# A change to a kernel

A Trainium2 kernel in Tile for eight cores. Each change is traced through the code before it is run; then its result is given, and at the end why.

## The inputs

From the reference program:

~~~python
kernel_name = 'mk_vit_tower_d1_tok_img768_r4_cad461'
~~~

The reference program's inputs, by name, type and shape, before any split over the cores:

~~~text
x: bfloat16 [64, 3, 96, 96]
L0_tok_ln1_g: bfloat16 [768]
L0_tok_ln1_b: bfloat16 [768]
L0_tok_W_lin: bfloat16 [768, 192]
L0_tok_b_lin: bfloat16 [192]
L0_tok_ln2_g: bfloat16 [192]
L0_tok_ln2_b: bfloat16 [192]
L0_tok_pos_embedding: bfloat16 [1, 37, 192]
L0_tok_cls_token: bfloat16 [1, 1, 192]
L0_attn_Wq: bfloat16 [192, 512]
L0_attn_Wk: bfloat16 [192, 512]
L0_attn_Wv: bfloat16 [192, 768]
L0_attn_Wrk: bfloat16 [32, 512]
L0_attn_r_w_bias: bfloat16 [8, 64]
L0_attn_r_r_bias: bfloat16 [8, 64]
L0_attn_Wo: bfloat16 [768, 192]
L0_attn_bo: bfloat16 [192]
L0_ffn_Wg: bfloat16 [192, 8]
L0_ffn_W1: bfloat16 [8, 192, 768]
L0_ffn_b1: bfloat16 [8, 768]
L0_ffn_W2: bfloat16 [8, 768, 192]
L0_ffn_b2: bfloat16 [8, 192]
~~~

## The kernel

This version passes the check below. Parts that the changes do not touch are left out, as marked.

~~~python
import numpy as np
import concourse.bass as bass
from concourse import mybir
f32 = mybir.dt.float32
bf16 = mybir.dt.bfloat16
u32 = mybir.dt.uint32
i32 = mybir.dt.int32
f16 = mybir.dt.float16
Act = mybir.ActivationFunctionType
Alu = mybir.AluOpType
AX = mybir.AxisListType
NB, T, D = 8, 37, 192
NT = NB * T
GRP = [(0, 3), (3, 3), (6, 2)]
CAP = int(1.25 * 64 * T * 2 / 8)
NREL = 2 * T - 1
ND = 1
NS = 8 - ND
def input_shard_spec():
    return {"x": (("core_a", "core_b", "hbm"), None, None, None)}
def _consts():
    import ml_dtypes
# ... lines 23 to 36 left out
    pos = np.arange(-T + 1, T, dtype=np.float32)
# ... lines 38 to 48 left out
def kernel(tc, ins, outs):
# ... lines 50 to 55 left out
    RP = 8 * NREL
    rd = nc.dram_tensor("rel_scratch", [4, 128, RP], bf16)
    hd = nc.dram_tensor("h2_scratch", [NT, D], f32)
    nc.scalar.preload_act_table_set("natural_log_exp_and_others")
    from contextlib import ExitStack
    with ExitStack() as es:
        cp = es.enter_context(tc.sbuf_pool(name="cp", bufs=1))
        wk = es.enter_context(tc.sbuf_pool(name="wk", bufs=2))
        sm = es.enter_context(tc.sbuf_pool(name="sm", bufs=3))
# ... lines 65 to 70 left out
        def pmid(shape, dt, name):
            return pm_.tile(shape, dt, name=name)
        def persist(shape, dt, name):
            return cp.tile(shape, dt, name=name)
        def mmt(shape, name, dt=f32):
            return pp.tile(shape, dt, name=name, tag="mm", bufs=7)
        XN = [pa.tile([48, 1536], bf16, name=f"xn{c}") for c in range(3)]
        XW = [pa.tile([48, 6, 256], bf16, name=f"xw{c}") for c in range(3)]
        Wf = pa.tile([128, 2, 3, D], bf16, name="wlin")
# ... lines 80 to 82 left out
        ROWS = persist([42, D], bf16, "rows")
# ... lines 84 to 95 left out
        def xload(c, eng):
            base = x[0:1]
            eng.dma_start(out=XN[c][:], in_=bass.AP(base.tensor, base.offset + c * 9216, [[27648, NB], [1536, 6], [1, 1536]]))
# ... lines 99 to 125 left out
        MF = tc.manual_schedule(engines={mybir.EngineType.PE, mybir.EngineType.Activation, mybir.EngineType.DVE})
        MF.__enter__()
        ones = persist([128, 128], bf16, "ones")
# ... lines 129 to 133 left out
        XT = pa.tile([128, 6, NB, T], bf16, name="xtok")
        X2 = pa.tile([128, 6, NB, T], bf16, name="xsq")
        hnT = [pmid([96, 2, nb, 64], bf16, f"hnT{g}") for g, (b0, nb) in enumerate(GRP)]
        Q2 = [pmid([128, 4, nb, 64], bf16, f"q2{g}") for g, (b0, nb) in enumerate(GRP)]
        KZ = [pmid([128, 4, nb, 2, T], bf16, f"kz{g}") for g, (b0, nb) in enumerate(GRP)]
        rkZ = pmid([128, 4, 2, NREL], bf16, "rkz")
        RK = [pmid([128, 8, T], bf16, f"rk{j}") for j in range(4)]
        PP = [pmid([128, 8, 64], bf16, f"pp{j}") for j in range(4)]
        PL = persist([128, 3, 9], f32, "pl")
        xT = persist([97, 2, NT], bf16, "xT")
        GW = pa.tile([128, 6, D + 1], bf16, name="gw")
        nc.vector.memset(XT[:, :, :, 0:1], 0.0)
        nc.vector.memset(X2[:, :, :, 0:1], 0.0)
        pwarm = pp.tile([128, 512], f32, name="warm", tag="warm", bufs=1)
        def warm(k):
            for _ in range(k):
                nc.tensor.matmul(pwarm[:], lhsT=ones[:], rhs=wz[:], start=True, stop=True)
# ... lines 151 to 154 left out
        XP = []
        def xw_(c):
            nc.vector.tensor_copy(XW[c][:].rearrange("p w (a q) -> p w a q", q=16), XN[c][:].rearrange("p (a w q) -> p w a q", w=6, q=16))
        def xt_(c):
            pt = mmt([128, 12, 48], "ps_xt", bf16)
            for hh in range(2):
                for w in range(6):
                    nc.tensor.transpose(pt[:, hh * 6 + w, :], XW[c][:, w, hh * 128:hh * 128 + 128], identb[:48, :48])
            XP.append(pt)
        def xe_(c, hh, eng):
            dst = XT[:, 2 * c + hh, :, 1:T].rearrange("p b (h w) -> p b h w", w=6)
            eng(dst, XP[c][:, hh * 6:hh * 6 + 6, :].rearrange("p w (b h) -> p b h w", h=6))
        def x2_(c):
            nc.vector.tensor_tensor(out=X2[:, 2 * c:2 * c + 2], in0=XT[:, 2 * c:2 * c + 2], in1=XT[:, 2 * c:2 * c + 2], op=Alu.mult)
        def gw_(c):
            nc.vector.tensor_scalar(out=GW[:, 2 * c, 0:D], in0=Wf[:, 0, c], scalar1=Glf[:, 0, c:c + 1], scalar2=None, op0=Alu.mult)
            nc.scalar.activation(GW[:, 2 * c + 1, 0:D], Wf[:, 1, c], Act.Copy, scale=Glf[:, 1, c:c + 1])
        VC, SC = nc.vector.tensor_copy, nc.scalar.copy
# ... lines 173 to 199 left out
        identf = persist([128, 128], f32, "identf")
# ... lines 201 to 205 left out
        WgF = persist([96, 2, 8], f32, "wgf")
# ... lines 207 to 213 left out
        iota = persist([128, NT], f32, "iota")
        nc.gpsimd.iota(iota[:], pattern=[[1, NT]], base=0, channel_multiplier=0, allow_small_or_imprecise_dtypes=True)
        tri = [persist([128, NT], bf16, f"tri{g}") for g in range(3)]
        for g in range(3):
            nc.gpsimd.memset(tri[g][:], 1.0)
            nc.gpsimd.affine_select(out=tri[g][:], in_=tri[g][:], pattern=[[1, NT]], compare_op=Alu.is_gt, fill=0.0, base=-111 * g, channel_multiplier=-1)
        def rstd_of(var_ap, n, tag):
            l = sm.tile([128, 1], f32, name=f"ln_{tag}")
            nc.scalar.activation(l[:n], var_ap, Act.Ln, bias=epst[:n])
            yield
            r = sm.tile([128, 1], f32, name=f"rs_{tag}")
            ei = nc.scalar.activation(r[:n], l[:n], Act.Exp, scale=-0.5)
            if tag == "l4":
                e1s.append(ei)
            return r
        def heat(op, k=1):
            for _ in range(k):
                mm = nc.tensor.matmul(pwarm[:], lhsT=ones[:], rhs=wz[:], start=True, stop=True)
                tc.add_manual_dep(mm.ins, op.ins.name, mybir.DependencyInfo(mybir.DependencyClass.Sync, mybir.DependencyReason.DATA), reason="clock")
        def lnstats(src, n, tag):
            st = sm.tile([128, 6], f32, name=f"bs_{tag}")
            (heat if tag == 'l2' else (lambda o: None))(nc.vector.bn_stats(out=st[:n], in_=src))
            mv = sm.tile([128, 2], f32, name=f"mv_{tag}")
            yield
            nc.vector.bn_aggr(out=mv[:n], in_=st[:n])
            yield
            r = yield from rstd_of(mv[:n, 1:2], n, tag)
            return mv, r
# ... lines 242 to 244 left out
        V = [pmid([128, 768], bf16, f"v{j}") for j in range(4)]
        OT = [pmid([96, 8, nb * T], bf16, f"ot{g}") for g, (b0, nb) in enumerate(GRP)]
        RS = [pmid([128, 8, NREL], bf16, f"rs{j}") for j in range(4)]
# ... lines 248 to 250 left out
        PB = persist([111, D], f32, "pb")
        g2 = persist([111, D], f32, "g2")
        bo = persist([111, D], f32, "bo")
        def img(b):
            return (0, b) if b < 3 else (1, b - 3) if b < 6 else (2, b - 6)
        e1s = []
        def after(a, b):
            tc.add_manual_dep(a.ins, b.ins.name, mybir.DependencyInfo(mybir.DependencyClass.NoSync, mybir.DependencyReason.DATA), reason="order")
        def drive(gens):
            gens = list(gens)
            while gens:
                nxt = []
                for gen in gens:
                    try:
                        next(gen)
                        nxt.append(gen)
                    except StopIteration:
                        pass
                gens = nxt
        def delayed(gen, k):
            for _ in range(k):
                yield
            yield from gen
        def tables():
            ps = mmt([128, 4, NREL], "ps_rk")
            for m in range(4):
                nc.tensor.matmul(ps[:, m], lhsT=Wrk[:, m * 128:(m + 1) * 128], rhs=peb, start=True, stop=True)
            for c in range(2):
                nc.scalar.copy(rkZ[c * 64:c * 64 + 64, :, c, :], ps[c * 64:c * 64 + 64])
        def rows_s():
            ps = mmt([111, D], "ps_s")
            for j in range(6):
                nc.tensor.matmul(ps[:], lhsT=ones[:, 0:111], rhs=GW[:, j, 0:D], start=(j == 0), stop=(j == 5))
            nc.scalar.copy(s_bc[:], ps[:])
        def rows_c():
            ps = mmt([111, D], "ps_c")
            for j in range(6):
                nc.tensor.matmul(ps[:], lhsT=Bl[:, j % 2, j // 2:j // 2 + 1].broadcast_to([128, 111]), rhs=Wf[:, j % 2, j // 2], start=(j == 0), stop=False)
            nc.tensor.matmul(ps[:], lhsT=sel[3], rhs=ROWS[:], start=False, stop=True)
            nc.scalar.copy(c_bc[:], ps[:])
        def rows_b():
            for i, dst in enumerate((PB, g2, bo)):
                ps = mmt([111, D], "ps_row")
                nc.tensor.matmul(ps[:], lhsT=sel[i], rhs=ROWS[:], start=True, stop=True)
                nc.scalar.copy(dst[:], ps[:])
        def tok(g):
            b0, nb = GRP[g]
            n = nb * T
            ps = mmt([111, D + 4], "ps_tok")
            for j in range(6):
                nc.tensor.matmul(ps[:n, 0:D + 1], lhsT=XT[:, j, b0:b0 + nb].rearrange("p b t -> p (b t)"), rhs=GW[:, j], start=(j == 0), stop=(j == 5))
# ... lines 302 to 304 left out
            mq = sm.tile([128, 1], f32, name="mq1")
            nc.scalar.activation(mq[:n], ps[:n, D:D + 1], Act.Square, scale=1.0 / 768)
            yield
            vr = sm.tile([128, 1], f32, name="vr1")
            heat(nc.vector.scalar_tensor_tensor(out=vr[:n], in0=ps[:n, D + 2:D + 3], scalar=1.0 / 768, in1=mq[:n], op0=Alu.mult, op1=Alu.subtract))
            yield
            rs = yield from rstd_of(vr[:n], n, "l1")
            yield
            nm = sm.tile([128, 1], f32, name="nm1")
            nc.vector.scalar_tensor_tensor(out=nm[:n], in0=ps[:n, D:D + 1], scalar=-1.0 / 768, in1=rs[:n], op0=Alu.mult, op1=Alu.mult)
            yield
            t1 = wk.tile([111, D], f32, name="t1", bufs=3)
            heat(nc.vector.scalar_tensor_tensor(out=t1[:n], in0=s_bc[:n], scalar=nm[:n], in1=c_bc[:n], op0=Alu.mult, op1=Alu.add))
            yield
            y = wk.tile([111, D], f32, name="y", bufs=3)
# ... lines 320 to 322 left out
            yn = wk.tile([111, D], f32, name="yn")
            heat(nc.vector.scalar_tensor_tensor(out=yn[:n], in0=y[:n], scalar=mv[:n, 0:1], in1=g2[:n], op0=Alu.subtract, op1=Alu.mult))
            yield
            heat(nc.vector.scalar_tensor_tensor(out=h[g][:n], in0=yn[:n], scalar=rs[:n], in1=PB[:n], op0=Alu.mult, op1=Alu.add))
# ... lines 327 to 329 left out
            hn = wk.tile([111, D], bf16, name="hn")
            if g == 0:
                nb_ = sm.tile([128, 1], f32, name="nb_")
                nc.vector.scalar_tensor_tensor(out=nb_[:n], in0=mv[:n, 0:1], scalar=-1.0, in1=rs[:n], op0=Alu.mult, op1=Alu.mult)
                yield
                nc.scalar.activation(hn[:n], h[g][:n], Act.Identity, bias=nb_[:n], scale=rs[:n])
            else:
                nc.vector.tensor_scalar(out=hn[:n], in0=h[g][:n], scalar1=mv[:n, 0:1], scalar2=rs[:n], op0=Alu.subtract, op1=Alu.mult)
            yield
            pt = mmt([96, 2, 128], "ps_hT", bf16)
            for k in range(2):
                nc.tensor.transpose(pt[:, k, 0:n], hn[:n, k * 96:(k + 1) * 96], identb[:n, :n])
            nc.vector.tensor_copy(hnT[g][:, :, :, 0:T], pt[:, :, 0:n].rearrange("p k (b t) -> p k b t", t=T))
            if g == 0:
                yield
                tables()
        def q_(g, defer=False):
            b0, nb = GRP[g]
            n = nb * T
            ps = mmt([128, 4, n], "ps_q")
            for m in range(4):
                for k in range(2):
                    nc.tensor.matmul(ps[:, m], lhsT=Wq[:, k, m * 128:(m + 1) * 128], rhs=hnT[g][:, k, :, 0:T], start=(k == 0), stop=(k == 1))
            if defer:
                yield
            nc.vector.scalar_tensor_tensor(out=Q2[g][:, :, :, 0:T].rearrange("p m b t -> p (m b) t"), in0=ps[:].rearrange("p m (b t) -> p (m b) t", t=T), scalar=0.125, in1=rbf[:, 1, :].unsqueeze(2).broadcast_to([128, 4, n]), op0=Alu.mult, op1=Alu.add)
        def k_(g):
            b0, nb = GRP[g]
            n = nb * T
            ps = mmt([128, 4, n], "ps_k")
            for m in range(4):
                for k in range(2):
                    nc.tensor.matmul(ps[:, m], lhsT=Wk[:, k, m * 128:(m + 1) * 128], rhs=hnT[g][:, k, :, 0:T], start=(k == 0), stop=(k == 1))
            nc.scalar.copy(KZ[g][0:64, :, :, 0, :].rearrange("p m b t -> p (m b) t"), ps[0:64].rearrange("p m (b t) -> p (m b) t", t=T))
            nc.vector.tensor_copy(KZ[g][64:128, :, :, 1, :].rearrange("p m b t -> p (m b) t"), ps[64:128].rearrange("p m (b t) -> p (m b) t", t=T))
        def v_(j):
            hs2 = wk.tile([96, 2, 2, 64], bf16, name="hs2", bufs=4)
# ... lines 367 to 369 left out
            for u in range(2):
                ps = mmt([128, 384], "ps_v")
                for k in range(2):
                    nc.tensor.matmul(ps[:], lhsT=hs2[:, k].rearrange("p i t -> p (i t)"), rhs=Wv[:, k, u * 384:(u + 1) * 384], start=(k == 0), stop=(k == 1))
                if u == 0:
                    nc.vector.tensor_copy(V[j][:, 0:384], ps[:])
                else:
                    nc.scalar.copy(V[j][:, 384:768], ps[:])
        def rel(j):
            for u in range(2):
                ps = mmt([128, 2, 2, NREL], "ps_r")
                for i in range(2):
                    g, bi = img(2 * j + i)
# ... lines 383 to 387 left out
                if u == 0 or j == 1:
                    nc.scalar.copy(dst, srcp)
                else:
                    nc.vector.tensor_copy(dst, srcp)
            nc.sync.dma_start(out=rd[j], in_=RS[j][:].rearrange("p h r -> p (h r)"))
        def rel_back(j, half):
            for i in range(2):
                base = rd[j]
                if i != half:
                    continue
                sk = bass.AP(base.tensor, base.offset + 64 * i * RP + T - 1, [[RP - 1, T], [NREL, 8], [1, T]])
                last = (nc.sync, nc.scalar)[i].dma_start(out=RK[j][64 * i:64 * i + T], in_=sk)
            return last
# ... lines 401 to 410 left out
        MQ = tc.manual_schedule(engines={mybir.EngineType.PE, mybir.EngineType.Activation, mybir.EngineType.DVE})
# ... lines 412 to 441 left out
        S_ = [persist([111, 128, 8], bf16, f"S{g}") for g in range(3)]
        Sc = [persist([111, NS, 128], bf16, f"Sc{g}") for g in range(3)]
        iota8 = persist([111, 128, 8], f16, "iota8")
        NG = [nb * T for b0, nb in GRP]
        TS = [slice(b0 * T, b0 * T + nb * T) for b0, nb in GRP]
        def h2_(g):
            n = NG[g]
            nc.vector.tensor_tensor(out=h2[g][:n], in0=pwo[g][:n], in1=hb[g][:n], op=Alu.add)
            nc.sync.dma_start(out=hd[TS[g], :], in_=h2[g][:n])
        MV, RSD = [], []
        STT = {}
        def bs_(g):
            n = NG[g]
            st = sm.tile([128, 6], f32, name="bs_l4")
            nc.vector.bn_stats(out=st[:n], in_=h2[g][:n])
            STT[g] = st
        def mv_(g):
            n = NG[g]
            mv = sm.tile([128, 2], f32, name="mv_l4")
            nc.vector.bn_aggr(out=mv[:n], in_=STT[g][:n])
            MV.append(mv)
            l = sm.tile([128, 1], f32, name="ln_l4")
            nc.scalar.activation(l[:n], mv[:n, 1:2], Act.Ln, bias=epst[:n])
            r = sm.tile([128, 1], f32, name="rs_l4")
            e1s.append(nc.scalar.activation(r[:n], l[:n], Act.Exp, scale=-0.5))
            RSD.append(r)
        def st_(g):
            bs_(g)
            mv_(g)
        EN = {mybir.EngineType.PE, mybir.EngineType.Activation, mybir.EngineType.DVE, mybir.EngineType.Pool}
        MS = tc.manual_schedule(engines=EN)
        pwo = []
        def wo_(g):
            ps = mmt([111, D], "ps_wo")
            for hh in range(8):
                nc.tensor.matmul(ps[:NG[g]], lhsT=OT[g][:, hh, :], rhs=Wo[:, hh], start=(hh == 0), stop=(hh == 7))
            pwo.append(ps)
        Xf = []
        def xf_(g):
            n = NG[g]
            xf = wk.tile([111, D], f32, name="xf", bufs=3)
            nc.vector.tensor_scalar(out=xf[:n], in0=h2[g][:n], scalar1=MV[g][:n, 0:1], scalar2=RSD[g][:n], op0=Alu.subtract, op1=Alu.mult)
            Xf.append(xf)
        XTF = []
        def xT_(g, pt):
            n = NG[g]
            for k in range(2):
                nc.tensor.transpose(pt[:, k, 0:n], Xf[g][:n, k * 96:(k + 1) * 96], identf[:n, :n])
        def xTf_(g, pt, eng):
            n = NG[g]
            xTf = wk.tile([96, 2, 111], f32, name="xTf", bufs=3)
            eng(xTf[:, :, 0:n], pt[:, :, 0:n])
            nc.gpsimd.tensor_copy(xT[0:96, :, TS[g]], xTf[:, :, 0:n])
            XTF.append(xTf)
        SP_, SD, EX, RI, PTS = [], [], [], [], []
        def S_mm(j):
            S = mmt([128, 8, T], "S")
            for i in range(2):
                r = slice(64 * i, 64 * i + 64)
                g, bi = img(2 * j + i)
                for m in range(4):
                    o = S[r, 2 * m:2 * m + 2, :]
                    nc.tensor.matmul(o, lhsT=Q2[g][:, m, bi, :], rhs=KZ[g][:, m, bi], start=(m == 0), stop=False, skip_group_check=True)
                    nc.tensor.matmul(o, lhsT=dB[:, m:m + 1].broadcast_to([128, 64]), rhs=KZ[g][:, m, bi], start=False, stop=False, skip_group_check=True)
                nc.tensor.matmul(S[r], lhsT=identb[:, r], rhs=RK[j][:], start=False, stop=True, skip_group_check=True)
            SP_.append(S)
        def sd_(j):
            mx = sm.tile([128, 8], f32, name="mx")
            nc.vector.tensor_reduce(out=mx[:], in_=SP_[j][:], axis=AX.X, op=Alu.max)
            sd = wk.tile([128, 8, T], f32, name="sd")
            nc.vector.tensor_tensor(out=sd[:], in0=SP_[j][:], in1=mx[:].unsqueeze(2).broadcast_to([128, 8, T]), op=Alu.subtract)
            ex = wk.tile([128, 8, T], f32, name="ex")
            nc.scalar.activation(ex[:], sd[:], Act.Exp)
            EX.append(ex)
        def su_(j):
            su = sm.tile([128, 8], f32, name="su")
            nc.vector.tensor_reduce(out=su[:], in_=EX[j][:], axis=AX.X, op=Alu.add)
            ri = sm.tile([128, 8], f32, name="ri")
            nc.vector.reciprocal(ri[:], su[:])
            nc.gpsimd.tensor_tensor(out=PP[j][:, :, 0:T], in0=EX[j][:], in1=ri[:].unsqueeze(2).broadcast_to([128, 8, T]), op=Alu.mult)
        def tp_(j):
            pt = mmt([128, 8, 64], "ptp", bf16)
            for i in range(2):
                r = slice(64 * i, 64 * i + 64)
                for hh in range(8):
                    nc.tensor.transpose(pt[r, hh, :], PP[j][r, hh, :], identb[r, r])
            PT = wk.tile([128, 8, T], bf16, name="PT")
            nc.scalar.copy(PT[:], pt[:, :, 0:T])
            PTS.append(PT)
        PV = {}
        def pvm_(j):
            PV[j] = [mmt([96, 8, T], f"po{i}") for i in range(2)]
            for hh in range(8):
                for i in range(2):
                    nc.tensor.matmul(PV[j][i][:, hh], lhsT=V[j][64 * i:64 * i + T, hh * 96:(hh + 1) * 96], rhs=PTS[j][64 * i:64 * i + T, hh, :], start=True, stop=True)
        def pve_(j, i, eng):
            g, bi = img(2 * j + i)
            eng(OT[g][:, :, bi * T:(bi + 1) * T], PV[j][i][:])
        def dum(k):
            for _ in range(k):
                nc.tensor.matmul(pwarm[:], lhsT=ones[:], rhs=wz[:], start=True, stop=True)
        AC, DV = nc.scalar.copy, nc.vector.tensor_copy
        with tc.manual_schedule(engines=EN):
            nc.gpsimd.tensor_copy(iota8[:], iota1[0:111].unsqueeze(2).broadcast_to([111, 128, 8]))
            nc.gpsimd.memset(xgT[96:97], 1.0)
            for j in range(4):
                S_mm(j)
            dum(5)
            sd_(0)
            sd_(1)
            su_(0)
            sd_(2)
            tp_(0)
            su_(1)
            dum(2)
            sd_(3)
            pvm_(0)
            tp_(1)
            pve_(0, 0, AC)
            pve_(0, 1, AC)
            su_(2)
            dum(2)
            pvm_(1)
            su_(3)
            pve_(1, 0, DV)
            pve_(1, 1, DV)
            tp_(2)
            dum(2)
            tp_(3)
            pvm_(2)
            pve_(2, 0, AC)
            pve_(2, 1, DV)
            wo_(0)
            h2_(0)
            bs_(0)
            pvm_(3)
            pve_(3, 0, AC)
            mv_(0)
            pve_(3, 1, DV)
            wo_(1)
            pt0 = mmt([96, 2, 128], "ps_xT0")
            pt1 = mmt([96, 2, 128], "ps_xT1")
            wo_(2)
            h2_(1)
            bs_(1)
            xf_(0)
            mv_(1)
            h2_(2)
            bs_(2)
            xT_(0, pt0)
            xTf_(0, pt0, nc.scalar.copy)
            dum(2)
            xf_(1)
            mv_(2)
            xT_(1, pt1)
        pp_cm.__exit__(None, None, None)
        pm_cm.__exit__(None, None, None)
        pb = es.enter_context(tc.sbuf_pool(name="pb", bufs=1, reuse_waits="tile"))
        pq = es.enter_context(tc.psum_pool(name="pq", bufs=1, reuse_waits="tile"))
        def pa_t(shape, name, dt=f32):
            return pq.tile(shape, dt, name=name, tag="a", bufs=3)
        def pb_t(shape, name):
            return pq.tile(shape, f32, name=name, tag="b", bufs=1)
        def pc_t(shape, name):
            return pq.tile(shape, f32, name=name, tag="c", bufs=4)
        Hd = [pb.tile([128, 6, NT], bf16, name=f"hd{e}") for e in range(ND)]
        Hs = pb.tile([128, NS * 6, 128], bf16, name="hs")
        OB = [persist([74, 2, D], bf16, f"ob{h}") for h in range(2)]
        OUTR = [pb.tile([74, 8, 2 * D], bf16, name=f"outr{h}") for h in range(2)]
        Y = [pb.tile([128, D], bf16, name=f"y{e}") for e in range(NS)]
        TT = pb.tile([128, NS, NT], bf16, name="tt")
        C = [pb.tile([128, NT], bf16, name=f"C{q}") for q in range(27)]
        Yd = [pb.tile([74, 4, D], f32, name=f"yd{e}") for e in range(ND)]
        h2P = pb.tile([74, 2, 2, D], f32, name="h2p")
        accP = pb.tile([74, 4, D], f32, name="accp")
        Hf = pb.tile([128, 6, NT], bf16, name="hf")
        G = persist([128, 8, 27], f32, "G")
        gt3 = persist([111, 3, 8], f32, "gt3")
        OW = persist([128, NT], f32, "OW")
        Mb = persist([128, 27, 8], bf16, "Mb")
        Ga = persist([128, 8, 3], f32, "Ga")
        hsum = persist([128, 8], f32, "hsum")
        hsb = persist([128, 8], bf16, "hsb")
        fl = persist([1, 8], i32, "fl")
        fa = persist([1, 1], f32, "fa")
        fai = persist([1, 1], i32, "fai")
        wkF = persist([111, 3, 8], f32, "wkF")
        wkN = persist([111, 3, 8], bf16, "wkN")
        ws = persist([128, NS], f32, "ws")
        wkTb = persist([128, NT], bf16, "wkTb")
        nc.gpsimd.memset(wkTb[:], 0.0)
        wkP = persist([74, 4, 8], f32, "wkP")
        grp8 = [list(range(8))]
        cs6 = [slice((m // 2) * 256 + m % 2, (m // 2) * 256 + 256, 2) for m in range(6)]
        BLK = [slice(148 * (b // 2) + b % 2, 148 * (b // 2) + 148, 2) for b in range(4)]
        nc.sync.dma_start(out=h2P[:].rearrange("p h x d -> p h (x d)"), in_=hd[:, :].rearrange("(h p x) d -> p h (x d)", h=2, x=2))
        MS.__enter__()
        warm2 = pb_t([128, 512], "warm2")
        def cool(k, w=512):
            for _ in range(k):
                nc.tensor.matmul(warm2[:, 0:w], lhsT=ones[:], rhs=wz[:, 0:w], start=True, stop=True)
        def pg_(g, pg):
            n = NG[g]
            for k in range(2):
                nc.tensor.matmul(pg[:n], lhsT=XTF[g][:, k, 0:n], rhs=WgF[:, k], start=(k == 0), stop=(k == 1))
        M8, I8, TH, O12, Mk, W0, PM = [], [], [], [], [], [], []
        def top_(g, pg):
            n = NG[g]
            m8 = sm.tile([128, 8], f32, name="m8")
            nc.vector.max(out=m8[:n], in_=pg[:n])
            i8 = sm.tile([128, 8], u32, name="i8")
            nc.vector.max_index(out=i8[:n], in_max=m8[:n], in_values=pg[:n])
            df = sm.tile([128, 1], f32, name="df")
            nc.vector.tensor_tensor(out=df[:n], in0=m8[:n, 1:2], in1=m8[:n, 0:1], op=Alu.subtract)
            th = sm.tile([128, 1], f32, name="th")
            nc.scalar.activation(th[:n], df[:n], Act.Tanh, scale=0.5)
            I8.append(i8)
            TH.append(th)
        def hot_(g):
            n = NG[g]
            i8f = sm.tile([128, 2], f32, name="i8f")
            nc.vector.tensor_copy(i8f[:n], I8[g][:n, 0:2])
            o = sm.tile([128, 2, 8], f32, name="o12")
            nc.vector.tensor_tensor(out=o[:n], in0=iota[:n, 0:8].unsqueeze(1).broadcast_to([n, 2, 8]), in1=i8f[:n].unsqueeze(2).broadcast_to([n, 2, 8]), op=Alu.is_equal)
            mk = sm.tile([128, 8], bf16, name="mk")
            nc.vector.tensor_tensor(out=mk[:n], in0=o[:n, 0], in1=o[:n, 1], op=Alu.add)
            O12.append(o)
            Mk.append(mk)
            w0 = sm.tile([128, 1], f32, name="w0")
            nc.gpsimd.tensor_scalar(out=w0[:n], in0=TH[g][:n], scalar1=-0.5, scalar2=0.5, op0=Alu.mult, op1=Alu.add)
            nc.gpsimd.tensor_scalar(out=PL[:n, g, 8:9], in0=w0[:n], scalar1=0.75, scalar2=None, op0=Alu.subtract)
            nc.gpsimd.tensor_tensor(out=PL[:n, g, 0:8], in0=o[:n, 0], in1=o[:n, 1], op=Alu.add)
            W0.append(w0)
        def pos_(g, pos):
            n = NG[g]
            for gg in range(g + 1):
                nc.tensor.matmul(pos[:n, g], lhsT=tri[gg][:NG[gg], TS[g]], rhs=Mk[gg][:NG[gg]], start=(gg == 0), stop=(gg == g))
        def pm_c(g, pos):
            n = NG[g]
            pm = sm.tile([128, 8], f16, name="pm")
            nc.vector.scalar_tensor_tensor(out=pm[:n], in0=pos[:n, g], scalar=1.0, in1=Mk[g][:n], op0=Alu.add, op1=Alu.mult)
            PM.append(pm)
        def S_c(g):
            n = NG[g]
            nc.vector.tensor_tensor(out=S_[g][:n], in0=iota8[:n], in1=PM[g][:n].unsqueeze(1).broadcast_to([n, 128, 8]), op=Alu.is_equal)
        def up_d(e, ms, c0, c1):
            w = c1 - c0
            ph = pc_t([128, len(ms), w], "phd")
            for r, m in enumerate(ms):
                nc.tensor.matmul(ph[:, r], lhsT=W1[:, e, 0, cs6[m]], rhs=xT[:, 0, c0:c1], start=True, stop=False)
                nc.tensor.matmul(ph[:, r], lhsT=W1[0:96, e, 1, cs6[m]], rhs=xT[0:96, 1, c0:c1], start=False, stop=True)
            nc.scalar.activation(Hd[e][:, ms[0]:ms[-1] + 1, c0:c1], ph[:], Act.Gelu)
        def w2(e, m):
            return W2[e // 2][:, e % 2, m // 2, m % 2]
        pre = nc.scalar.preload_act_table_set("gelu_and_others")
        xTf_(1, pt1, nc.vector.tensor_copy)
        pg0 = pa_t([111, 8], "ps_g0")
        cool(1)
        pg_(0, pg0)
        xf_(2)
        for g in range(3):
            nc.gpsimd.tensor_copy(xb[g][:NG[g]], Xf[g][:NG[g]])
        pt2 = pa_t([96, 2, 128], "ps_xT2")
        pg1 = pa_t([111, 8], "ps_g1")
        cool(1)
        pg_(1, pg1)
        xT_(2, pt2)
        top_(0, pg0)
        top_(1, pg1)
        xTf_(2, pt2, nc.vector.tensor_copy)
        hot_(0)
        hot_(1)
        up_d(0, [0, 1], 0, 222)
        pg2 = pa_t([111, 8], "ps_g2")
        cool(1)
        pg_(2, pg2)
        top_(2, pg2)
        hot_(2)
        up_d(0, [2, 3], 0, 222)
        cool(1)
        pos = pb_t([111, 4, 8], "pos")
        pos_(0, pos)
        pos_(1, pos)
        pm_c(0, pos)
        pm_c(1, pos)
        up_d(0, [4, 5], 0, 222)
        for e in range(ND):
            up_d(e, list(range(6)), 222, NT)
        pos_(2, pos)
        for g in range(3):
            nc.tensor.matmul(pos[0:1, 3], lhsT=ones[:NG[g], 0:1], rhs=Mk[g][:NG[g]], start=(g == 0), stop=(g == 2))
        for e in range(1, ND):
            for q in range(3):
                up_d(e, [2 * q, 2 * q + 1], 0, 222)
        pw = pa_t([128, NT], "pw")
        for g in range(3):
            nc.tensor.transpose(pw[:, TS[g]], PL[:NG[g], g, 8:9].broadcast_to([NG[g], 128]), identf[:NG[g], :NG[g]])
        nc.scalar.copy(OW[:], pw[:])
        S_c(0)
        S_c(1)
        pm_c(2, pos)
        S_c(2)
        with tc.collective(replica_groups=grp8, shared_outs=[G[:]], sems=1) as cc:
            (recv,) = cc.sems
            cc.remote_dma_broadcast_einops(G[:], PL[:].rearrange("p a b -> p (a b)"), remote_sem=recv, repeat="R p f -> S p R f")
            cc.wait_inc(recv, 16, acquire=[G[:]])
        Gv = G[:].rearrange("p r (a b) -> p r a b", b=9)
        NA, NP = 3, 7
        NB2 = NS - 4
        def gather(p, e0, g):
            n = NG[g]
            for k in range(2):
                ne = min(4, NS - e0)
                nc.tensor.matmul(p[k][:], lhsT=xb[g][:n, k * 96:(k + 1) * 96], rhs=S_[g][:n, :, ND + e0:ND + e0 + ne].rearrange("p s e -> p e s"), start=(g == 0), stop=(g == 2))
        def flat(t):
            return t[:].rearrange("p e s -> p (e s)")
        def down_d(b):
            py = pa_t([74, D], "pyd")
            for m in range(6):
                nc.tensor.matmul(py[:], lhsT=Hd[0][:, m, BLK[b]], rhs=w2(0, m), start=(m == 0), stop=(m == 5))
            return py
        def sg_(q):
            nc.scalar.activation(C[q][:], OW[:], Act.Sign, scale=-1.0, bias=Ga[:, q // 3, q % 3:q % 3 + 1])
        def cmp(eng, q):
            eng.tensor_scalar(out=C[q][:], in0=OW[:], scalar1=Ga[:, q // 3, q % 3:q % 3 + 1], scalar2=None, op0=Alu.is_lt)
        def tt_(es_, cp_):
            ne = len(es_)
            pt = pa_t([128, 3, 298], "ptt", bf16)
            for j, i in enumerate(es_):
                for g in range(3):
                    nc.tensor.transpose(pt[:, j, g * 112:g * 112 + NG[g]], S_[g][:NG[g], :, ND + i], identb[:NG[g], :NG[g]])
            a, z = es_[0], es_[-1] + 1
            cp_(TT[:, a:z, 0:222].rearrange("p i (g t) -> p i g t", t=111), pt[:, 0:ne, 0:224].rearrange("p i (g t) -> p i g t", t=112)[:, :, :, 0:111])
            cp_(TT[:, a:z, 222:296], pt[:, 0:ne, 224:298])
        chunks = [(i, m) for i in range(NS) for m in range(6)]
        order = [0, 1, 2] + list(range(10, 16)) + [3, 4, 5, 16, 17, 18, 19, 20, 6, 7, 21, 22, 23, 8, 9, 27, 24, 25, 26]
        def pr_(i0, i1):
            for i in range(i0, i1):
                q = order[i]
                for g in range(3):
                    w = 128 if g < 2 else NG[2]
                    t0 = GRP[g][0] * T
                    nc.tensor.matmul(pr[:w, g], lhsT=ones[:, 0:w] if q == 27 else C[q][:, t0:t0 + w], rhs=hsb[:] if q == 27 else Mb[:, q], start=(i == 0 and g == 0), stop=(i == 27), skip_group_check=True)
        def down_mm(i, f=pa_t):
            py = f([128, D], "py")
            for m in range(6):
                nc.tensor.matmul(py[:], lhsT=Hs[:, i * 6 + m, :], rhs=w2(ND + i, m), start=(m == 0), stop=(m == 5))
            return py
        def up(u):
            cc_ = chunks[4 * u:4 * u + 4]
            ph = pc_t([128, 4, 128], "ph")
            for j, (i, m) in enumerate(cc_):
                e = ND + i
                ss = slice(i * 128, i * 128 + 128)
                nc.tensor.matmul(ph[:, j], lhsT=W1[:, e, 0, cs6[m]], rhs=xgT[:, 0, ss], start=True, stop=False)
                nc.tensor.matmul(ph[:, j], lhsT=W1[0:96, e, 1, cs6[m]], rhs=xgT[0:96, 1, ss], start=False, stop=True)
            nc.scalar.activation(Hs[:, 4 * u:4 * u + len(cc_), :], ph[:, 0:len(cc_)], Act.Gelu)
        gx = [pc_t([96, 4, 128], f"gx{k}") for k in range(2)]
        gy = [pc_t([96, NB2, 128], f"gy{k}") for k in range(2)]
# ... lines 801 to 803 left out
        for g in range(3):
            gather(gy, 4, g)
        nc.vector.tensor_tensor(out=Ga[:], in0=Gv[:, :, :, 8], in1=delta[:].unsqueeze(2).broadcast_to([128, 8, 3]), op=Alu.add)
        nc.gpsimd.tensor_scalar(out=Mb[:, 0:NA].rearrange("p (r a) e -> p r a e", a=3), in0=Gv[:, 0:NA // 3, :, 0:8], scalar1=0.5, scalar2=None, op0=Alu.mult)
        nc.gpsimd.tensor_copy(Mb[:, NA:24].rearrange("p (r a) e -> p r a e", a=3), Gv[:, NA // 3:8, :, 0:8])
        nc.gpsimd.tensor_copy(Mb[:, 24:27], PL[:, :, 0:8])
        for q in range(NA, NA + NP):
            cmp(nc.gpsimd, q)
        for g in range(3):
            n = NG[g]
            w1 = sm.tile([128, 1], f32, name="w1")
            nc.gpsimd.tensor_scalar(out=w1[:n], in0=TH[g][:n], scalar1=0.5, scalar2=0.5, op0=Alu.mult, op1=Alu.add)
            g1 = sm.tile([128, 8], f32, name="g1")
            nc.gpsimd.tensor_scalar(out=g1[:n], in0=O12[g][:n, 0], scalar1=W0[g][:n], scalar2=None, op0=Alu.mult)
            g2_ = sm.tile([128, 8], f32, name="g2_")
            nc.gpsimd.tensor_scalar(out=g2_[:n], in0=O12[g][:n, 1], scalar1=w1[:n], scalar2=None, op0=Alu.mult)
            nc.gpsimd.tensor_tensor(out=gt3[:n, g], in0=g1[:n], in1=g2_[:n], op=Alu.add)
        for g in range(1):
            nc.gpsimd.tensor_copy(Sc[g][:NG[g]], S_[g][:NG[g], :, ND:8].rearrange("p s e -> p e s"))
        dq = list(range(NA + NP, 24))
        sg_(0)
        cmp(nc.vector, dq[0])
        cmp(nc.vector, dq[1])
        nc.vector.tensor_copy(xgT[0:96, 0, 0:512], flat(gx[0]))
        nc.scalar.copy(xgT[0:96, 1, 0:512], flat(gx[1]))
        for q in dq[2:4]:
            cmp(nc.vector, q)
        sg_(1)
        nc.vector.tensor_copy(xgT[0:96, 0, 512:NS * 128], flat(gy[0]))
        nc.scalar.copy(xgT[0:96, 1, 512:NS * 128], flat(gy[1]))
        sg_(2)
        for q in dq[4:6]:
            cmp(nc.vector, q)
        nc.vector.tensor_reduce(out=fa[:], in_=pos[0:1, 3, ND:8], axis=AX.X, op=Alu.max)
        nc.vector.tensor_scalar(out=fl[:], in0=pos[0:1, 3], scalar1=128.0, scalar2=None, op0=Alu.is_gt)
        nc.vector.tensor_scalar(out=fai[:], in0=fa[:], scalar1=128.0, scalar2=None, op0=Alu.is_gt)
        pr = pb_t([128, 3, 8], "pr")
        nc.scalar.copy(Yd[0][:, 0], down_d(0)[:])
        up(0)
        up(1)
        up(2)
        nc.scalar.copy(Yd[0][:, 1], down_d(1)[:])
        for q in dq[6:10]:
            cmp(nc.vector, q)
        up(3)
        tt_(list(range(0, 3)), nc.vector.tensor_copy)
        up(4)
        pr_(0, 5)
# ... lines 852 to 858 left out
        for g in range(3):
            c1 = wk.tile([128, NT], f32, name="c1", bufs=3)
            nc.vector.scalar_tensor_tensor(out=c1[:], in0=OW[:], scalar=PL[:, g, 8:9], in1=tri[g][:], op0=Alu.is_equal, op1=Alu.mult)
            c1s.append(c1)
        up(6)
        tt_(list(range(3, 6)), nc.vector.tensor_copy)
        pr_(9, 12)
        up(7)
        pr_(12, 17)
        for g in range(3):
            nc.vector.scalar_tensor_tensor(out=C[24 + g][:], in0=OW[:], scalar=PL[:, g, 8:9], in1=c1s[g][:], op0=Alu.is_lt, op1=Alu.add)
        up(8)
        pr_(17, 22)
        tt_([6], nc.vector.tensor_copy)
        nc.vector.tensor_copy(Sc[2][:NG[2]], S_[2][:NG[2], :, ND:8].rearrange("p s e -> p e s"))
        up(9)
        pr_(22, 25)
        up(10)
        nc.scalar.copy(Sc[1][:NG[1]], S_[1][:NG[1], :, ND:8].rearrange("p s e -> p e s"))
        pys = [down_mm(0)]
        pr_(25, 28)
        pys.append(down_mm(1))
        for n, a in ((111, slice(0, 2)), (74, slice(2, 3))):
            nc.vector.scalar_tensor_tensor(out=wkF[:n, a], in0=pr[:n, a], scalar=float(CAP), in1=gt3[:n, a], op0=Alu.is_lt, op1=Alu.mult)
        for n, a in ((111, slice(0, 2)), (74, slice(2, 3))):
            nc.vector.tensor_copy(wkN[:n, a], wkF[:n, a])
        def down_ev(i, py):
            if i % 2:
                nc.vector.tensor_scalar(out=Y[i][:], in0=py[:], scalar1=ws[:, i:i + 1], scalar2=None, op0=Alu.mult)
            else:
                nc.scalar.activation(Y[i][:], py[:], Act.Copy, scale=ws[:, i:i + 1])
        nc.scalar.copy(Yd[0][:, 2], down_d(2)[:])
        pws = pb_t([128, NS], "pws")
        for i in range(NS):
            for g in range(3):
                nc.tensor.matmul(pws[:, i:i + 1], lhsT=Sc[g][:NG[g], i], rhs=wkN[:NG[g], g, ND + i:ND + i + 1], start=(g == 0), stop=(g == 2))
        nc.vector.tensor_copy(ws[:], pws[:])
        pys.append(down_mm(2))
        down_ev(0, pys[0])
        down_ev(1, pys[1])
        down_ev(2, pys[2])
        py3 = down_mm(3, pc_t)
        pk = pb_t([8, NT], "pkt")
        for g in range(3):
            nc.tensor.matmul(pk[:, TS[g]], lhsT=wkN[:NG[g], g], rhs=identb[:NG[g], :NG[g]], start=True, stop=True)
        nc.scalar.copy(wkTb[0:8], pk[:])
        down_ev(3, py3)
        py4 = down_mm(4, pc_t)
        down_ev(4, py4)
        nc.scalar.copy(Yd[0][:, 3], down_d(3)[:])
        pk2 = pb_t([74, 4, 8], "pkp")
        for b in range(4):
            nc.tensor.matmul(pk2[:, b], lhsT=wkTb[0:8, BLK[b]], rhs=identb[:8, :8], start=True, stop=True)
        nc.vector.tensor_copy(wkP[:], pk2[:])
        def acc_(b, y):
            nc.vector.scalar_tensor_tensor(out=accP[:, b], in0=y, scalar=wkP[:, b, 0:1], in1=h2P[:, b // 2, b % 2], op0=Alu.mult, op1=Alu.add)
# ... lines 915 to 921 left out
        def po_(b):
            nc.tensor.matmul(po[b][:], lhsT=wkTb[:, BLK[b]], rhs=b2[:], start=True, stop=False)
            for i in range(NS):
                nc.tensor.matmul(po[b][:], lhsT=TT[:, i, BLK[b]], rhs=Y[i][:], start=False, stop=(i == NS - 1))
# ... lines 926 to 930 left out
        ENG = [mybir.EngineType.PE, mybir.EngineType.Activation, mybir.EngineType.Pool]
        fv = nc.values_load(fai[0:1, 0:1], engines=ENG, min_val=0, max_val=1)
        with tc.If(fv > 0):
            pt8 = pb_t([8, NT], "pt8")
            for g in range(3):
                n = NG[g]
                ov = sm.tile([128, 8], f32, name="ov")
                nc.gpsimd.tensor_scalar(out=ov[:n], in0=PM[g][:n], scalar1=128.0, scalar2=None, op0=Alu.is_gt)
                nc.gpsimd.tensor_tensor(out=ov[:n], in0=ov[:n], in1=wkF[:n, g], op=Alu.mult)
                nc.tensor.transpose(pt8[:, TS[g]], ov[:n], identf[:n, :n])
            oT = sm.tile([8, NT], f32, name="oT", bufs=1)
            nc.scalar.copy(oT[:], pt8[:])
            pq4 = pb_t([74, 4, 8], "pq4")
            for b in range(4):
                nc.tensor.transpose(pq4[:, b], oT[:, BLK[b]], identf[:8, :8])
            oP = sm.tile([74, 4, 8], f32, name="oP", bufs=1)
            nc.scalar.copy(oP[:], pq4[:])
            for e in range(ND, 8):
                ev = nc.values_load(fl[0:1, e:e + 1], engines=ENG, min_val=0, max_val=1)
                with tc.If(ev > 0):
                    for m in range(6):
                        pf = pb_t([128, NT], "pf")
                        nc.tensor.matmul(pf[:], lhsT=W1[:, e, 0, cs6[m]], rhs=xT[:, 0, :], start=True, stop=False)
                        nc.tensor.matmul(pf[:], lhsT=W1[0:96, e, 1, cs6[m]], rhs=xT[0:96, 1, :], start=False, stop=True)
                        nc.scalar.activation(Hf[:, m, :], pf[:], Act.Gelu)
                    for b in range(4):
                        py = pb_t([74, D], "pyf")
                        for m in range(6):
                            nc.tensor.matmul(py[:], lhsT=Hf[:, m, BLK[b]], rhs=w2(e, m), start=(m == 0), stop=(m == 5))
                        yf = wk.tile([74, D], f32, name="yf")
                        nc.scalar.activation(yf[:], py[:], Act.Copy, scale=oP[:, b, e:e + 1])
                        dst = accP[:, b]
                        nc.gpsimd.tensor_tensor(out=dst, in0=dst, in1=yf[:], op=Alu.add)
        of = out[:].rearrange("(r b) t d -> r (b t) d", r=8)
        def ob_(b):
            nc.vector.tensor_tensor(out=OB[b // 2][:, b % 2], in0=po[b][:], in1=accP[:, b], op=Alu.add)
# ... lines 967 to 969 left out
        ob_(3)
        with tc.collective(replica_groups=grp8, shared_outs=[OUTR[0][:], OUTR[1][:]], sems=2) as cc:
            for h in range(2):
                cc.remote_dma_broadcast_einops(OUTR[h][:], OB[h][:].rearrange("p x d -> p (x d)"), remote_sem=cc.sems[h], repeat="R p f -> S p R f")
            for h in range(2):
                cc.wait_inc(cc.sems[h], 16, acquire=[OUTR[h][:]])
        for h in range(2):
            nc.sync.dma_start(out=of[:, 148 * h:148 * h + 148].rearrange("r (p x) d -> p r (x d)", x=2), in_=OUTR[h][:])
        MS.__exit__(None, None, None)
~~~

## The check

Each version is built for the chip and then run in the instruction-level simulator with its race detector on. The run must end, and the outputs must be finite and agree with the reference within bounds. A version can fail by a data race, a semaphore race, a deadlock, NaN or inf, wrong values, a read of memory that it has not written, or a refusal by the build. The simulator fills memory that was never written with NaN and refuses most reads of bytes that still belong to an earlier tile. Tile gives a tile its slot at its first write; tiles of one tag take their slots in the order in which the code first writes them, while other ready work may be reordered; a deadlock over slots is found when the kernel is built.

## Change 1, to the kernel above

~~~diff
--- before.py
+++ after.py
@@ -540,6 +540,23 @@
         def dum(k):
             for _ in range(k):
                 nc.tensor.matmul(pwarm[:], lhsT=ones[:], rhs=wz[:], start=True, stop=True)
+        def pg_(g, pg):
+            n = NG[g]
+            for k in range(2):
+                nc.tensor.matmul(pg[:n], lhsT=XTF[g][:, k, 0:n], rhs=WgF[:, k], start=(k == 0), stop=(k == 1))
+        M8, I8, TH, O12, Mk, W0, PM = [], [], [], [], [], [], []
+        def top_(g, pg):
+            n = NG[g]
+            m8 = sm.tile([128, 8], f32, name="m8")
+            nc.vector.max(out=m8[:n], in_=pg[:n])
+            i8 = sm.tile([128, 8], u32, name="i8")
+            nc.vector.max_index(out=i8[:n], in_max=m8[:n], in_values=pg[:n])
+            df = sm.tile([128, 1], f32, name="df")
+            nc.vector.tensor_tensor(out=df[:n], in0=m8[:n, 1:2], in1=m8[:n, 0:1], op=Alu.subtract)
+            th = sm.tile([128, 1], f32, name="th")
+            nc.scalar.activation(th[:n], df[:n], Act.Tanh, scale=0.5)
+            I8.append(i8)
+            TH.append(th)
         AC, DV = nc.scalar.copy, nc.vector.tensor_copy
         with tc.manual_schedule(engines=EN):
             nc.gpsimd.tensor_copy(iota8[:], iota1[0:111].unsqueeze(2).broadcast_to([111, 128, 8]))
@@ -576,24 +593,31 @@
             bs_(0)
             pvm_(3)
             pve_(3, 0, AC)
+            pve_(3, 1, AC)
             mv_(0)
-            pve_(3, 1, DV)
             wo_(1)
-            pt0 = mmt([96, 2, 128], "ps_xT0")
-            pt1 = mmt([96, 2, 128], "ps_xT1")
+            pt = [mmt([96, 2, 128], f"ps_xT{g}") for g in range(3)]
             wo_(2)
             h2_(1)
+            xf_(0)
             bs_(1)
-            xf_(0)
+            h2_(2)
             mv_(1)
-            h2_(2)
             bs_(2)
-            xT_(0, pt0)
-            xTf_(0, pt0, nc.scalar.copy)
-            dum(2)
+            xT_(0, pt[0])
+            xTf_(0, pt[0], nc.scalar.copy)
+            mv_(2)
+            dum(1)
+            pg0 = mmt([111, 8], "ps_g0")
+            pg_(0, pg0)
+            dum(1)
             xf_(1)
-            mv_(2)
-            xT_(1, pt1)
+            top_(0, pg0)
+            xf_(2)
+            xT_(1, pt[1])
+            pre = nc.scalar.preload_act_table_set("gelu_and_others")
+            xTf_(1, pt[1], nc.vector.tensor_copy)
+            xT_(2, pt[2])
         pp_cm.__exit__(None, None, None)
         pm_cm.__exit__(None, None, None)
         pb = es.enter_context(tc.sbuf_pool(name="pb", bufs=1, reuse_waits="tile"))
@@ -640,23 +664,6 @@
         def cool(k, w=512):
             for _ in range(k):
                 nc.tensor.matmul(warm2[:, 0:w], lhsT=ones[:], rhs=wz[:, 0:w], start=True, stop=True)
-        def pg_(g, pg):
-            n = NG[g]
-            for k in range(2):
-                nc.tensor.matmul(pg[:n], lhsT=XTF[g][:, k, 0:n], rhs=WgF[:, k], start=(k == 0), stop=(k == 1))
-        M8, I8, TH, O12, Mk, W0, PM = [], [], [], [], [], [], []
-        def top_(g, pg):
-            n = NG[g]
-            m8 = sm.tile([128, 8], f32, name="m8")
-            nc.vector.max(out=m8[:n], in_=pg[:n])
-            i8 = sm.tile([128, 8], u32, name="i8")
-            nc.vector.max_index(out=i8[:n], in_max=m8[:n], in_values=pg[:n])
-            df = sm.tile([128, 1], f32, name="df")
-            nc.vector.tensor_tensor(out=df[:n], in0=m8[:n, 1:2], in1=m8[:n, 0:1], op=Alu.subtract)
-            th = sm.tile([128, 1], f32, name="th")
-            nc.scalar.activation(th[:n], df[:n], Act.Tanh, scale=0.5)
-            I8.append(i8)
-            TH.append(th)
         def hot_(g):
             n = NG[g]
             i8f = sm.tile([128, 2], f32, name="i8f")
@@ -693,46 +700,38 @@
             nc.scalar.activation(Hd[e][:, ms[0]:ms[-1] + 1, c0:c1], ph[:], Act.Gelu)
         def w2(e, m):
             return W2[e // 2][:, e % 2, m // 2, m % 2]
-        pre = nc.scalar.preload_act_table_set("gelu_and_others")
-        xTf_(1, pt1, nc.vector.tensor_copy)
-        pg0 = pa_t([111, 8], "ps_g0")
-        cool(1)
-        pg_(0, pg0)
-        xf_(2)
+        pg1 = pa_t([111, 8], "ps_g1")
+        pg_(1, pg1)
+        xTf_(2, pt[2], nc.vector.tensor_copy)
+        hot_(0)
+        pg2 = pa_t([111, 8], "ps_g2")
+        pg_(2, pg2)
+        top_(1, pg1)
         for g in range(3):
             nc.gpsimd.tensor_copy(xb[g][:NG[g]], Xf[g][:NG[g]])
-        pt2 = pa_t([96, 2, 128], "ps_xT2")
-        pg1 = pa_t([111, 8], "ps_g1")
-        cool(1)
-        pg_(1, pg1)
-        xT_(2, pt2)
-        top_(0, pg0)
-        top_(1, pg1)
-        xTf_(2, pt2, nc.vector.tensor_copy)
-        hot_(0)
+        top_(2, pg2)
         hot_(1)
         up_d(0, [0, 1], 0, 222)
-        pg2 = pa_t([111, 8], "ps_g2")
-        cool(1)
-        pg_(2, pg2)
-        top_(2, pg2)
         hot_(2)
         up_d(0, [2, 3], 0, 222)
-        cool(1)
         pos = pb_t([111, 4, 8], "pos")
         pos_(0, pos)
         pos_(1, pos)
         pm_c(0, pos)
         pm_c(1, pos)
+        pos_(2, pos)
+        for g in range(3):
+            nc.tensor.matmul(pos[0:1, 3], lhsT=ones[:NG[g], 0:1], rhs=Mk[g][:NG[g]], start=(g == 0), stop=(g == 2))
         up_d(0, [4, 5], 0, 222)
-        for e in range(ND):
-            up_d(e, list(range(6)), 222, NT)
-        pos_(2, pos)
-        for g in range(3):
-            nc.tensor.matmul(pos[0:1, 3], lhsT=ones[:NG[g], 0:1], rhs=Mk[g][:NG[g]], start=(g == 0), stop=(g == 2))
-        for e in range(1, ND):
-            for q in range(3):
-                up_d(e, [2 * q, 2 * q + 1], 0, 222)
+        up_d(0, list(range(6)), 222, NT)
+        S_c(0)
+        pm_c(2, pos)
+        S_c(1)
+        S_c(2)
+        with tc.collective(replica_groups=grp8, shared_outs=[G[:]], sems=1) as cc:
+            (recv,) = cc.sems
+            cc.remote_dma_broadcast_einops(G[:], PL[:].rearrange("p a b -> p (a b)"), remote_sem=recv, repeat="R p f -> S p R f")
+            cc.wait_inc(recv, 16, acquire=[G[:]])
         pw = pa_t([128, NT], "pw")
         for g in range(3):
             nc.tensor.transpose(pw[:, TS[g]], PL[:NG[g], g, 8:9].broadcast_to([NG[g], 128]), identf[:NG[g], :NG[g]])
~~~

### Trace

1. The diff, in order.
 - Hunk 1 moves `pg_`, the lists `M8 ... PM` and `top_` up before the attention block; the bodies are unchanged.
 - Hunk 2 sends `pve_(3, 1)` to ScalarE, makes three `ps_xT` tiles in tag "mm", reorders `h2_/bs_/mv_/xf_`, and adds `pg0` (tag "mm"), `pg_(0)`, `top_(0)`, `xf_(2)`, `pre`, `xTf_(1)` and `xT_(2)`.
 - Hunk 3 removes the definitions at the old place.
 - Hunk 4 drops the `cool` calls, moves `pg1`, `pg2`, `hot_`, `top_`, `pos_(2)` and the count matmul, and reduces the `up_d` calls. It adds `S_c(0)`, `pm_c(2, pos)`, `S_c(1)`, `S_c(2)` and a whole `tc.collective` on G before `pw`.

2. Names in hunks 1 and 3. `pg_` uses `NG`, `XTF` and `WgF`, and `top_` uses `sm`, `I8` and `TH`; all exist before the first call. `hot_`, `pm_c` and `S_c` stay below and read the same lists. `W0` and `PM` are created once. These hunks close.

3. "mm" slots in hunk 2: do three transposes plus `pg0` exceed 7 buffers? First writes from `pvm_(3)` on run po0(3), po1(3), wo1, wo2, xT0, pg0, xT1, xT2. The seventh is xT1, and the eighth, xT2, takes the slot of po0(3), whose only reader is `pve_(3, 0, AC)`, much earlier. The slot before po0 is wo0, read by `h2_(0)` before that. Every holder has a reader ahead of the writer that needs the slot, so no cycle arises here.

4. Operands in hunk 2. `pg_(0)` reads `XTF[0]`, appended by `xTf_(0, pt[0], ...)` two lines earlier. `xf_(1)` needs `MV[1]` and `RSD[1]` from `mv_(1)`, which precedes it; `xf_(2)` needs `mv_(2)`, which now precedes it; `xf_(2)` also needs `h2[2]`, written by `h2_(2)`. `MV` is appended in the order 0, 1, 2 and `Xf` likewise. `xT_(2, pt[2])` reads `Xf[2]`. VectorE reads `pg0` from PSUM as its single PSUM tensor, or with m8 in SBUF for `max_index`. The f32 output fits a bank. `pve_(3, 1, AC)` changes only the engine, and the OT[2] bytes are the same.

5. Activation table: `top_(0)` runs Tanh before `pre`, while the natural-log set may be active. Does that give garbage? The Trainium skill's ScalarE page says the back end puts a load before every activation that needs one. At most that costs a switch, so wrong values do not follow.

6. PSUM across the pool change. `xTf_(2, pt[2], ...)` reads `pt[2]` after `pp_cm.__exit__`, as `pt1` was read before. The new pool has `reuse_waits="tile"`, so a tile on `pt[2]`'s bank waits for that read. Were `pg1` on it, PE would wait for `xTf_(2)` on DVE, which needs only `xT_(2)`, already earlier on PE. No cycle is formed. Tag "a" now runs pg1, pg2, pw over 3 buffers, with pt2 and pg0 gone; the next "a" tile after pw waits for `top_(1)`, which does not depend on it.

7. `pos` in hunk 4. `pos_(2)` reads `Mk[2]` from `hot_(2)`, which precedes it. Its matmuls and the count matmul open their groups one after another in one bank, so a `start` clears bits of closed groups only and their data remain. `pm_c(0)` and `pm_c(1)` read columns 0 and 1 before those writes, and Tile tracks the bank. `up_d(0, list(range(6)), 222, NT)` has a [128, 6, 74] f32 output, 1776 bytes, inside a bank. With ND = 1 the removed `for e in range(1, ND)` loop ran zero times.

8. What remains after the hunk? The hunk ends with the three `pw` context lines. Its old count is 46: 3 context, 6 removed, 2 context, 9 removed, 2 context, 4 removed, 2 context, 1 removed, 6 context, 8 removed, 3 context, which sums to 46. So nothing after `pw` is removed. The kernel still continues with `nc.scalar.copy(OW[:], pw[:])`, then
 `S_c(0)`, `S_c(1)`, `pm_c(2, pos)`, `S_c(2)` and the first `with tc.collective(... shared_outs=[G[:]] ...)`.
 The block therefore now runs twice.

9. The second `pm_c(2, pos)`: what does it take? `pm = sm.tile([128, 8], f16, name="pm")` comes from `sm`, opened with `bufs=3`, and no `bufs` override is given. First writes of this tag:
 - `pm_c(0)`: slot 0, PM[0].
 - `pm_c(1)`: slot 1, PM[1].
 - `pm_c(2)`, new place: slot 2, PM[2].
 - `pm_c(2)`, old place: a fourth tile, PM[3], needing one of the three slots back.
 Before the change there were exactly three.

10. When are the three released? `S_c` reads `PM[g]`, and the last of those reads, `S_c(2)`, uses PM[2]. The later reader lies in the overflow block: `nc.gpsimd.tensor_scalar(out=ov[:n], in0=PM[g][:n], scalar1=128.0, ...)` for g = 0, 1, 2, that is PM[0], PM[1] and PM[2]. A tile's release depends on all its accessors, so none of the three slots is free until the `tc.If(fv > 0)` block has passed.

11. Can that block run before the fourth `pm` write? `MS` is a manual schedule over PE, Activation, DVE and Pool, so DVE keeps the written order and the write stands at the second `pm_c(2, pos)`. The If is guarded by `fai`, written on DVE by `nc.vector.tensor_scalar(out=fai[:], ...)` well behind it. The block also reads `wkF`, made on DVE from `pr`, again behind it. So DVE waits at the fourth `pm` for Pool's reads in the If, and the If waits for DVE instructions behind that write. This is a cycle whatever slot is chosen, and it does not depend on whether the If would be taken at run time.

12. Could another slot exist? The tag is the tile's name "pm" and the pool is `sm`. Nothing printed gives it more buffers, and an unseen extra user of the tag would only worsen it.

13. The other repeated parts. The second `S_c` calls rewrite `S_` with the same values. The second collective broadcasts the same PL into G with its own semaphore; the printed lines do not show how a peer's earlier write is ordered against it, but it never runs, since the slot cycle stops the build.

14. Weighing. Hunks 1 to 3 and the moved routing hold up. The one certain fault is the fourth `pm` tile against three slots that stay occupied until the overflow block. It is found when the kernel is built, ahead of any race over the doubled collective, so a deadlock is to be expected.

Verdict before the run: it deadlocks (chance of passing: 4 in 100).

### Result

The version deadlocked.

~~~text
concourse.bass_interp.DeadlockException: Deadlock detected!
Tile pm_1328 (needed by I-1329, InstTensorScalarPtr from kernel.py::689) is waiting for a slot of tag 'pm' (without tag= or offset=, a tile's tag is its name) of pool 'sm' (bufs=3); all of that tag's slots are held by pm_1281, pm_1283, pm_1312.
If the tiles on a line above must be live at the same time, raise bufs= for their tag or give some of them another tag.
Core 0, ins I-1330, InstTensorTensor from kernel.py::693 deadlocked waiting for instruction I-1329, InstTensorScalarPtr from kernel.py::689 to start in instruction I-1330
Core 0, ins I-1343, InstMatmult from kernel.py::754 deadlocked waiting for instruction I-1330, InstTensorTensor from kernel.py::693 to complete in instruction I-1343
Core 0, ins I-1344, InstMatmult from kernel.py::754 deadlocked waiting for instruction I-1330, InstTensorTensor from kernel.py::693 to complete in instruction I-1344
Core 0, ins I-1344, InstMatmult from kernel.py::754 deadlocked waiting for instruction I-1343, InstMatmult from kernel.py::754 to start in instruction I-1344
Core 0, ins I-1345, InstMatmult from kernel.py::754 deadlocked waiting for instruction I-1344, InstMatmult from kernel.py::754 to start in instruction I-1345
Core 0, ins I-1348, InstMatmult from kernel.py::754 deadlocked waiting for instruction I-1347, Inst
~~~

## Trying a fix

Steps 8 to 11 found this fault. Line 689 is `pm_c`: pm_1328 is the repeated call's fourth tile, and pm_1281, pm_1283 and pm_1312 fill `bufs=3`. Line 693 is the `S_c` behind it. The message is cut. The old copies must go, the collective included.

~~~diff
--- before.py
+++ after.py
@@ -737,12 +737,4 @@
             nc.tensor.transpose(pw[:, TS[g]], PL[:NG[g], g, 8:9].broadcast_to([NG[g], 128]), identf[:NG[g], :NG[g]])
         nc.scalar.copy(OW[:], pw[:])
-        S_c(0)
-        S_c(1)
-        pm_c(2, pos)
-        S_c(2)
-        with tc.collective(replica_groups=grp8, shared_outs=[G[:]], sems=1) as cc:
-            (recv,) = cc.sems
-            cc.remote_dma_broadcast_einops(G[:], PL[:].rearrange("p a b -> p (a b)"), remote_sem=recv, repeat="R p f -> S p R f")
-            cc.wait_inc(recv, 16, acquire=[G[:]])
         Gv = G[:].rearrange("p r (a b) -> p r a b", b=9)
         NA, NP = 3, 7
~~~

Tag "pm" is back to three tiles in three slots, and `PM`, `S_` and G are each produced once, before `gather` and `Ga` read them. Tag "a" holds pg1, pg2 and pw, all with early readers. `warm2` is now unwritten in the printed lines, but the run had already passed `pos` in its slot. The remaining risk is a fault in the moved routing or in left-out lines that the build deadlock hid; it looks small. Chance of passing: 86 in 100.

The patched version passed the check.

The run confirms that three "pm" tiles fit and that the moved routing passes the check; it was not run on a chip. The patch cures the fault for the check and gives up nothing that the change set out to do. For the slot cycle alone only the later `pm_c(2, pos)` has to go.

## Why change 1 failed

The rule comes from the code and the message: a tag has `bufs` slots, and a slot frees only after all its tile's accessors, even one inside a later `tc.If`. The kernel before the change has the same overflow reads of `PM[g]`, but makes three "pm" tiles for three slots, so no "pm" write waits for that block. The change leaves `pm_c(2, pos)` in two places, and the write of the fourth tile stands on DVE ahead of the write of `fai`, which the block needs.

On a chip. The build stops while the instructions are being ordered, so no program exists and nothing reaches a chip.

The trace in hindsight. Steps 8 to 11 decided it and hold. The message confirms the tag, its three slots and the waiting tile, which closes step 12's doubt about other buffers.

Step 4 is false in two counts. `pve_(3, 1, AC)` is said to change "only the engine", but the call also moves ahead of `mv_(0)`; it still follows `pvm_(3)` and precedes `wo_(2)`, so nothing comes of it. `XTF[0]` is said to be appended "two lines earlier". Between `xTf_(0, pt[0], ...)` and `pg_(0, pg0)` stand `mv_(2)`, `dum(1)` and the `pg0` line, so it is four lines earlier; the conclusion stands.

Step 13's doubt over the doubled collective was not tested. The patched version has only one collective on G, so that doubling is gone there.

To carry over. When a change moves a block earlier, check that the old copy is really deleted. If it is not, count the first writes per tag against `bufs` and find the last reader of each tile, including readers inside a later conditional block.
